# Field-pair tower: PSUM ring shared by bilinear products, transposes and dense layers; pair sums split into two half-height matmuls; finer phases and chunk sizes (1, 3, 4, 4, 4)

A Trainium2 kernel in raw Bass, reviewed for correctness before it was run.

## The reference

~~~python
import numpy as np
import jax
import jax.numpy as jnp
def _softmax(x, axis=-1):
    return jax.nn.softmax(x, axis=axis)
def _gelu(x):
    return jax.nn.gelu(x, approximate=True)
def _silu(x):
    return jax.nn.silu(x)
def _sigmoid(x):
    return jax.nn.sigmoid(x)
def _layernorm(x, axis=-1, eps=1e-05):
    m = jnp.mean(x, axis=axis, keepdims=True)
    v = jnp.var(x, axis=axis, keepdims=True)
    return (x - m) / jnp.sqrt(v + eps)
def _scatter_add(tgt, idx, src, axis=0):
    return tgt.at[idx].add(src)
def _segment_sum(src, seg, n):
    return jax.ops.segment_sum(src, seg, n)
kernel_name = 'mk_dlrm_tower_d1_rec_r8_edc466'
def setup_inputs(seed: int=0):
    np.random.seed(seed)
    _w = jnp.asarray
    def _rec_inputs():
        import jax
        import jax.numpy as jnp
        _tk = jax.random.key(seed)
        dense_ctx = jax.random.normal(jax.random.fold_in(_tk, 190), (2048, 16), jnp.float32)
        ids = jnp.stack([jax.random.randint(jax.random.fold_in(_tk, 200 + f), (2048,), 0, v, jnp.int32) for f, v in enumerate([12500, 1000, 12500, 1250, 1250, 12500, 12500, 12500, 1250, 1000, 12500, 12500, 1000, 1250, 125000, 12500, 12500, 1250, 12500, 1250, 1000, 125000, 1000, 12500, 1250, 1000, 12500, 1000, 1250, 12500, 12500, 12500])], axis=1)
        tbl_0 = 0.05 * jax.random.normal(jax.random.fold_in(_tk, 500 + 0), (12500, 64), jnp.float32)
        tbl_1 = 0.05 * jax.random.normal(jax.random.fold_in(_tk, 500 + 1), (1000, 64), jnp.float32)
        tbl_2 = 0.05 * jax.random.normal(jax.random.fold_in(_tk, 500 + 2), (12500, 64), jnp.float32)
        tbl_3 = 0.05 * jax.random.normal(jax.random.fold_in(_tk, 500 + 3), (1250, 64), jnp.float32)
        tbl_4 = 0.05 * jax.random.normal(jax.random.fold_in(_tk, 500 + 4), (1250, 64), jnp.float32)
        tbl_5 = 0.05 * jax.random.normal(jax.random.fold_in(_tk, 500 + 5), (12500, 64), jnp.float32)
        tbl_6 = 0.05 * jax.random.normal(jax.random.fold_in(_tk, 500 + 6), (12500, 64), jnp.float32)
        tbl_7 = 0.05 * jax.random.normal(jax.random.fold_in(_tk, 500 + 7), (12500, 64), jnp.float32)
        tbl_8 = 0.05 * jax.random.normal(jax.random.fold_in(_tk, 500 + 8), (1250, 64), jnp.float32)
        tbl_9 = 0.05 * jax.random.normal(jax.random.fold_in(_tk, 500 + 9), (1000, 64), jnp.float32)
        tbl_10 = 0.05 * jax.random.normal(jax.random.fold_in(_tk, 500 + 10), (12500, 64), jnp.float32)
        tbl_11 = 0.05 * jax.random.normal(jax.random.fold_in(_tk, 500 + 11), (12500, 64), jnp.float32)
        tbl_12 = 0.05 * jax.random.normal(jax.random.fold_in(_tk, 500 + 12), (1000, 64), jnp.float32)
        tbl_13 = 0.05 * jax.random.normal(jax.random.fold_in(_tk, 500 + 13), (1250, 64), jnp.float32)
        tbl_14 = 0.05 * jax.random.normal(jax.random.fold_in(_tk, 500 + 14), (125000, 64), jnp.float32)
        tbl_15 = 0.05 * jax.random.normal(jax.random.fold_in(_tk, 500 + 15), (12500, 64), jnp.float32)
        tbl_16 = 0.05 * jax.random.normal(jax.random.fold_in(_tk, 500 + 16), (12500, 64), jnp.float32)
        tbl_17 = 0.05 * jax.random.normal(jax.random.fold_in(_tk, 500 + 17), (1250, 64), jnp.float32)
        tbl_18 = 0.05 * jax.random.normal(jax.random.fold_in(_tk, 500 + 18), (12500, 64), jnp.float32)
        tbl_19 = 0.05 * jax.random.normal(jax.random.fold_in(_tk, 500 + 19), (1250, 64), jnp.float32)
        tbl_20 = 0.05 * jax.random.normal(jax.random.fold_in(_tk, 500 + 20), (1000, 64), jnp.float32)
        tbl_21 = 0.05 * jax.random.normal(jax.random.fold_in(_tk, 500 + 21), (125000, 64), jnp.float32)
        tbl_22 = 0.05 * jax.random.normal(jax.random.fold_in(_tk, 500 + 22), (1000, 64), jnp.float32)
        tbl_23 = 0.05 * jax.random.normal(jax.random.fold_in(_tk, 500 + 23), (12500, 64), jnp.float32)
        tbl_24 = 0.05 * jax.random.normal(jax.random.fold_in(_tk, 500 + 24), (1250, 64), jnp.float32)
        tbl_25 = 0.05 * jax.random.normal(jax.random.fold_in(_tk, 500 + 25), (1000, 64), jnp.float32)
        tbl_26 = 0.05 * jax.random.normal(jax.random.fold_in(_tk, 500 + 26), (12500, 64), jnp.float32)
        tbl_27 = 0.05 * jax.random.normal(jax.random.fold_in(_tk, 500 + 27), (1000, 64), jnp.float32)
        tbl_28 = 0.05 * jax.random.normal(jax.random.fold_in(_tk, 500 + 28), (1250, 64), jnp.float32)
        tbl_29 = 0.05 * jax.random.normal(jax.random.fold_in(_tk, 500 + 29), (12500, 64), jnp.float32)
        tbl_30 = 0.05 * jax.random.normal(jax.random.fold_in(_tk, 500 + 30), (12500, 64), jnp.float32)
        tbl_31 = 0.05 * jax.random.normal(jax.random.fold_in(_tk, 500 + 31), (12500, 64), jnp.float32)
        _rk = jax.random.fold_in(_tk, 7)
        W_top1 = 0.0606339 * jax.random.normal(jax.random.fold_in(_tk, 801), (272, 512), jnp.float32)
        W_top2 = 0.0441942 * jax.random.normal(jax.random.fold_in(_tk, 802), (512, 256), jnp.float32)
        W_top3 = 0.0625 * jax.random.normal(jax.random.fold_in(_tk, 803), (256, 1), jnp.float32)
        b_top1 = jnp.zeros((512,), jnp.float32)
        b_top2 = jnp.zeros((256,), jnp.float32)
        return (dense_ctx, ids, tbl_0, tbl_1, tbl_2, tbl_3, tbl_4, tbl_5, tbl_6, tbl_7, tbl_8, tbl_9, tbl_10, tbl_11, tbl_12, tbl_13, tbl_14, tbl_15, tbl_16, tbl_17, tbl_18, tbl_19, tbl_20, tbl_21, tbl_22, tbl_23, tbl_24, tbl_25, tbl_26, tbl_27, tbl_28, tbl_29, tbl_30, tbl_31, W_top1, b_top1, W_top2, b_top2, W_top3)
    dense_ctx, ids, tbl_0, tbl_1, tbl_2, tbl_3, tbl_4, tbl_5, tbl_6, tbl_7, tbl_8, tbl_9, tbl_10, tbl_11, tbl_12, tbl_13, tbl_14, tbl_15, tbl_16, tbl_17, tbl_18, tbl_19, tbl_20, tbl_21, tbl_22, tbl_23, tbl_24, tbl_25, tbl_26, tbl_27, tbl_28, tbl_29, tbl_30, tbl_31, W_top1, b_top1, W_top2, b_top2, W_top3 = _rec_inputs()
    def _L0_rec_setup():
        import jax, jax.numpy as jnp
        import numpy as np
        EMB_DIM = 64
        NUM_FIELDS = 32
        NUM_PAIRS = NUM_FIELDS * (NUM_FIELDS - 1) // 2
        D1 = 256
        BATCH = 256
        key = jax.random.key(seed)
        k1, k2, k3 = jax.random.split(key, 3)
        feat_emb = jax.random.normal(k1, (BATCH, NUM_FIELDS, EMB_DIM), dtype=jnp.float32)
        lim_k = float(np.sqrt(6.0 / (EMB_DIM + EMB_DIM)))
        kernel = jax.random.uniform(k2, (EMB_DIM, NUM_PAIRS, EMB_DIM), minval=-lim_k, maxval=lim_k, dtype=jnp.float32)
        lim_w = float(np.sqrt(6.0 / (NUM_PAIRS + D1)))
        W = jax.random.uniform(k3, (D1, NUM_PAIRS), minval=-lim_w, maxval=lim_w, dtype=jnp.float32)
        b = jnp.zeros((D1,), dtype=jnp.float32)
        return {'feat_emb': feat_emb, 'kernel': kernel, 'W': W, 'b': b}
    _L0_rec_all = _L0_rec_setup()
    _L0_rec_in = {k: v for k, v in _L0_rec_all.items() if k in ('kernel', 'W', 'b')}
    del _L0_rec_all
    return {'dense_ctx': dense_ctx, 'ids': ids, 'tbl_0': tbl_0, 'tbl_1': tbl_1, 'tbl_2': tbl_2, 'tbl_3': tbl_3, 'tbl_4': tbl_4, 'tbl_5': tbl_5, 'tbl_6': tbl_6, 'tbl_7': tbl_7, 'tbl_8': tbl_8, 'tbl_9': tbl_9, 'tbl_10': tbl_10, 'tbl_11': tbl_11, 'tbl_12': tbl_12, 'tbl_13': tbl_13, 'tbl_14': tbl_14, 'tbl_15': tbl_15, 'tbl_16': tbl_16, 'tbl_17': tbl_17, 'tbl_18': tbl_18, 'tbl_19': tbl_19, 'tbl_20': tbl_20, 'tbl_21': tbl_21, 'tbl_22': tbl_22, 'tbl_23': tbl_23, 'tbl_24': tbl_24, 'tbl_25': tbl_25, 'tbl_26': tbl_26, 'tbl_27': tbl_27, 'tbl_28': tbl_28, 'tbl_29': tbl_29, 'tbl_30': tbl_30, 'tbl_31': tbl_31, 'W_top1': W_top1, 'b_top1': b_top1, 'W_top2': W_top2, 'b_top2': b_top2, 'W_top3': W_top3, 'L0_rec_kernel': _L0_rec_in['kernel'], 'L0_rec_W': _L0_rec_in['W'], 'L0_rec_b': _L0_rec_in['b']}
def reference(dense_ctx, ids, tbl_0, tbl_1, tbl_2, tbl_3, tbl_4, tbl_5, tbl_6, tbl_7, tbl_8, tbl_9, tbl_10, tbl_11, tbl_12, tbl_13, tbl_14, tbl_15, tbl_16, tbl_17, tbl_18, tbl_19, tbl_20, tbl_21, tbl_22, tbl_23, tbl_24, tbl_25, tbl_26, tbl_27, tbl_28, tbl_29, tbl_30, tbl_31, W_top1, b_top1, W_top2, b_top2, W_top3, L0_rec_kernel, L0_rec_W, L0_rec_b):
    import jax
    import jax.numpy as jnp
    def _L0_rec_ref(feat_emb, kernel, W, b):
        import jax, jax.numpy as jnp
        import numpy as np
        EMB_DIM = 64
        NUM_FIELDS = 32
        NUM_PAIRS = NUM_FIELDS * (NUM_FIELDS - 1) // 2
        D1 = 256
        BATCH = 256
        num_fields = feat_emb.shape[1]
        rows, cols = np.triu_indices(num_fields, k=1)
        p = feat_emb[:, rows, :]
        q = feat_emb[:, cols, :]
        pij = jnp.einsum('bpe,dpe,bpd->bp', p, kernel, q)
        return pij @ W.T + b
    e = jnp.stack([tbl_0[ids[:, 0]], tbl_1[ids[:, 1]], tbl_2[ids[:, 2]], tbl_3[ids[:, 3]], tbl_4[ids[:, 4]], tbl_5[ids[:, 5]], tbl_6[ids[:, 6]], tbl_7[ids[:, 7]], tbl_8[ids[:, 8]], tbl_9[ids[:, 9]], tbl_10[ids[:, 10]], tbl_11[ids[:, 11]], tbl_12[ids[:, 12]], tbl_13[ids[:, 13]], tbl_14[ids[:, 14]], tbl_15[ids[:, 15]], tbl_16[ids[:, 16]], tbl_17[ids[:, 17]], tbl_18[ids[:, 18]], tbl_19[ids[:, 19]], tbl_20[ids[:, 20]], tbl_21[ids[:, 21]], tbl_22[ids[:, 22]], tbl_23[ids[:, 23]], tbl_24[ids[:, 24]], tbl_25[ids[:, 25]], tbl_26[ids[:, 26]], tbl_27[ids[:, 27]], tbl_28[ids[:, 28]], tbl_29[ids[:, 29]], tbl_30[ids[:, 30]], tbl_31[ids[:, 31]]], axis=1)
    z = _L0_rec_ref(e, L0_rec_kernel, L0_rec_W, L0_rec_b)
    z = z.reshape(z.shape[0], -1)
    h = jnp.concatenate([z, dense_ctx], axis=1)
    h = jnp.maximum(h @ W_top1 + b_top1, 0.0)
    h = jnp.maximum(h @ W_top2 + b_top2, 0.0)
    y = h @ W_top3
    return y
_drawn_inputs = setup_inputs
def setup_inputs(seed=0):
    import zlib
    import numpy as np
    out = dict(_drawn_inputs(seed))
    spreads = {'b_top1': (0.0, 0.1), 'b_top2': (0.0, 0.1), 'L0_rec_b': (0.0, 0.1)}
    factors = {'tbl_0': 3.315,
     'tbl_1': 3.028,
     'tbl_2': 3.277,
     'tbl_3': 3.129,
     'tbl_4': 3.495,
     'tbl_5': 3.306,
     'tbl_6': 3.106,
     'tbl_7': 3.179,
     'tbl_8': 3.274,
     'tbl_9': 2.909,
     'tbl_10': 3.265,
     'tbl_11': 3.041,
     'tbl_12': 3.141,
     'tbl_13': 3.235,
     'tbl_14': 3.106,
     'tbl_15': 3.204,
     'tbl_16': 3.382,
     'tbl_17': 3.158,
     'tbl_18': 3.296,
     'tbl_19': 2.921,
     'tbl_20': 3.072,
     'tbl_21': 3.363,
     'tbl_22': 3.569,
     'tbl_23': 2.911,
     'tbl_24': 3.365,
     'tbl_25': 2.944,
     'tbl_26': 3.168,
     'tbl_27': 3.373,
     'tbl_28': 3.32,
     'tbl_29': 3.346,
     'tbl_30': 3.191,
     'tbl_31': 3.218}
    for name, (base, spread) in spreads.items():
        noise = np.random.default_rng([zlib.crc32(name.encode()), seed]).standard_normal(out[name].shape)
        drawn = base * np.exp(spread * noise) if base else spread * noise
        out[name] = jnp.asarray(drawn.astype(out[name].dtype))
    for name, factor in factors.items():
        out[name] = (out[name] * factor).astype(out[name].dtype)
    return out
~~~

## The kernel before

This version passed the check below.

~~~python
from contextlib import ExitStack
import concourse.bass as bass
from concourse import mybir
NUM_FIELDS = 32
EMB = 64
BATCH = 2048
DENSE = 16
D1 = 256
H1 = 512
H2 = 256
P = 128
COLS = 512
DOUBLES = NUM_FIELDS // 2
CHUNK_TILES = (2, 2, 4, 4, 4)
CHUNKS = [(sum(CHUNK_TILES[:i]), tiles) for i, tiles in enumerate(CHUNK_TILES)]
NCHUNKS = len(CHUNKS)
assert sum(CHUNK_TILES) * P == BATCH
SLOTS = []
for _m in range(1, DOUBLES):
    SLOTS += [(_m, _j) for _j in range(_m)]
    if _m % 4 == 3:
        SLOTS += [(_m - 2, None), (_m, None)]
NSLOTS = len(SLOTS)
FIRST_SLOT = {m: SLOTS.index((m, 0)) for m in range(1, DOUBLES)}
SLOT_BLOCK = []
BLOCKS = []
for _m, _j in SLOTS:
    SLOT_BLOCK.append(len(BLOCKS))
    BLOCKS += [(_m, None, 0)] if _j is None else [(_m, _j, 0), (_m, _j, 1)]
NBLOCKS = len(BLOCKS)
NQUADS = NBLOCKS // 4
assert NBLOCKS == 248
GROUP_QUADS = 16
NGROUPS = -(-NQUADS // GROUP_QUADS)
PHASE = 4
NPHASES = NSLOTS // PHASE
RING = 3
PROD_BLOCKS = 16
PROD_QUADS = PROD_BLOCKS // 4
TURNS_AHEAD = 4
SPARE_AT = 2 * (NQUADS - (NGROUPS - 1) * GROUP_QUADS)
SPARE = 32 - SPARE_AT
assert 4 * SPARE == DENSE
LAYER_TERMS = [NGROUPS] * 4 + [4] * 2 + [2]
NOUTS = len(LAYER_TERMS)
H1_OUTS, H2_OUTS = 4, 6
FIRST_LAYER_PHASE = 2
K_PIECES = [(1, 3), (4, 5), (6, 7), (8, 9), (10, 11), (12, 13), (14, 14), (15, 15)]
def row_slots(m):
    return [s for s, (row, j) in enumerate(SLOTS) if row == m and j is not None]
def piece_range(piece):
    first, last = K_PIECES[piece]
    start = FIRST_SLOT[first]
    end = FIRST_SLOT[last + 1] if last + 1 < DOUBLES else NSLOTS
    return start, end
def piece_of(s):
    return next(n for n in range(len(K_PIECES)) if piece_range(n)[0] <= s < piece_range(n)[1])
def last_slot_of_double(j):
    return max(s for s, (m, p) in enumerate(SLOTS) if j in (m, p) or (p is None and j == m - 1))
LAST_SLOT = [last_slot_of_double(j) for j in range(DOUBLES)]
def pair_index(r, c):
    return r * NUM_FIELDS - r * (r + 1) // 2 + c - r - 1
def block_pairs(n):
    m, j, half = BLOCKS[n]
    if j is None:
        return (2 * m, 2 * m + 1), (2 * m - 2, 2 * m - 1)
    return (2 * j, 2 * m + half), (2 * j + 1, 2 * m + half)
def sum_rows():
    rows = [0] * (NGROUPS * P)
    for n in range(NBLOCKS):
        quad = n // 4
        at = quad // GROUP_QUADS * P + n % 4 * 32 + 2 * (quad % GROUP_QUADS)
        rows[at:at + 2] = [pair_index(*pair) for pair in block_pairs(n)]
    return rows
def quads_done(phase):
    if phase < 0:
        return 0
    if phase >= NPHASES - 1:
        return NQUADS
    return SLOT_BLOCK[(phase + 1) * PHASE] // 4
def program():
    steps = [("fold", 0, 0)]
    steps += [("turn", 0, j) for j in range(TURNS_AHEAD)]
    for i in range(NCHUNKS):
        for phase in range(NPHASES):
            steps += [("slot", i, s) for s in range(phase * PHASE, (phase + 1) * PHASE)]
            if i == 0:
                turned = [j for j in range(TURNS_AHEAD, DOUBLES) if FIRST_SLOT[j] // PHASE - 1 == phase]
            else:
                turned = [TURNS_AHEAD + phase] if TURNS_AHEAD + phase < DOUBLES else []
            steps += [("turn", i, j) for j in turned]
            if i + 1 < NCHUNKS and phase >= NPHASES - TURNS_AHEAD:
                steps.append(("turn", i + 1, phase - NPHASES + TURNS_AHEAD))
            if phase == 0 and i > 0:
                steps += [("sum", i - 1, q) for q in range(quads_done(NPHASES - 2), NQUADS)]
            steps += [("sum", i, q) for q in range(quads_done(phase - 2), quads_done(phase - 1))]
            if i > 0 and 0 <= phase - FIRST_LAYER_PHASE < NOUTS:
                steps.append(("layer", i - 1, phase - FIRST_LAYER_PHASE))
    steps += [("sum", NCHUNKS - 1, q) for q in range(quads_done(NPHASES - 2), NQUADS)]
    steps += [("layer", NCHUNKS - 1, k) for k in range(NOUTS)]
    return steps
PROGRAM = program()
SHARED = [step for step in PROGRAM if step[0] in ("turn", "layer")]
SHARED_USE = {step: n for n, step in enumerate(SHARED)}
def turns_before(n):
    return sum(step[0] == "turn" for step in SHARED[:n])
def layers_before(n):
    return sum(step[0] == "layer" for step in SHARED[:n])
TURN_USE = {step[1:]: n for n, step in enumerate(step for step in SHARED if step[0] == "turn")}
def wait(engine, semaphore, count):
    if count > 0:
        engine.wait_ge(semaphore, count)
def build(nc, tables, ids, dense_t, k_slots, w_cols, l0_b, w_top1, b_top1, w_top2, b_top2, w_top3, out):
    fp32 = mybir.dt.float32
    i32 = mybir.dt.int32
    u32 = mybir.dt.uint32
    ALU = mybir.AluOpType
    ACT = mybir.ActivationFunctionType
    with ExitStack() as ctx:
        def sb(name, shape, dt=fp32):
            return ctx.enter_context(nc.sbuf_tensor(name, shape, dt))
        def psum(name, shape):
            return ctx.enter_context(nc.psum_tensor(name, shape, fp32))
        def sem(name):
            return ctx.enter_context(nc.semaphore(name))
        k_sb = sb("k_sb", [P, NSLOTS, P])
        emb = sb("emb", [P, DOUBLES, 4, 2, EMB])
        emb_t = sb("emb_t", [P, DOUBLES, COLS])
        prod = sb("prod", [P, PROD_BLOCKS, COLS])
        ids_sb = sb("ids_sb", [P, BATCH // P, NUM_FIELDS], i32)
        ident = sb("ident", [P, P])
        pair_sel = sb("pair_sel", [P, 62])
        w_comb_sb = sb("w_comb_sb", [P, NGROUPS, H1])
        b_comb_sb = sb("b_comb_sb", [P, H1 // P])
        w2_sb = sb("w2_sb", [P, H1 // P, H2])
        w3_sb = sb("w3_sb", [P, H2 // P])
        l0_b_sb = sb("l0_b_sb", [P, D1 // P])
        b1_sb = sb("b1_sb", [P, H1 // P])
        b2_sb = sb("b2_sb", [P, H2 // P])
        sums_sb = sb("sums_sb", [P, NGROUPS, COLS])
        h1_sb = sb("h1_sb", [P, H1 // P, COLS])
        h2_sb = sb("h2_sb", [P, H2 // P, COLS])
        y_sb = sb("y_sb", [1, BATCH])
        w_cols_sb, w1_sb = h1_sb[:, 0:D1 // P, :], h1_sb[:, D1 // P:, :]
        bilinear = psum("bilinear", [P, 2 * RING, COLS])
        sums = psum("sums", [P, COLS])
        shared = psum("shared", [P, COLS])
        s_ids = [sem(f"s_ids{n}") for n in range(2)]
        s_k = [sem(f"s_k{n}") for n in range(len(K_PIECES))]
        s_factors = sem("s_factors")
        s_weights = sem("s_weights")
        s_consts = sem("s_consts")
        s_ident = sem("s_ident")
        s_folded = sem("s_folded")
        s_folded_out = sem("s_folded_out")
        s_gathered = [sem(f"s_gathered{j}") for j in range(DOUBLES)]
        s_turned = sem("s_turned")
        s_emb_t = sem("s_emb_t")
        s_bilinear = sem("s_bilinear")
        s_prod = sem("s_prod")
        s_summed = sem("s_summed")
        s_sums_out = sem("s_sums_out")
        s_dense = sem("s_dense")
        s_layer = sem("s_layer")
        s_layer_out = sem("s_layer_out")
        s_stored = sem("s_stored")
        def cols(i):
            return CHUNKS[i][1] * P
        def gathered_count(i):
            return 32 * (CHUNKS[i][0] + CHUNKS[i][1])
        block = ctx.enter_context(nc.Block())
        @block.sync
        def _(sp):
            ids_by_tile = ids.rearrange("(t p) f -> p t f", p=P)
            first = CHUNK_TILES[0]
            sp.dma_start(ids_sb[:, 0:first, :], ids_by_tile[:, 0:first, :]).then_inc(s_ids[0], 16)
            for piece in range(len(K_PIECES)):
                start, end = piece_range(piece)
                sp.dma_start(k_sb[:, start:end, :], k_slots[:, start:end, :]).then_inc(s_k[piece], 16)
                if piece == 0:
                    sp.dma_start(ids_sb[:, first:, :], ids_by_tile[:, first:, :]).then_inc(s_ids[1], 16)
            for i in range(NCHUNKS):
                at = CHUNKS[i][0] * P
                sp.wait_ge(s_sums_out, (i + 1) * NGROUPS)
                for b in range(4):
                    sp.dma_start(sums_sb[32 * b + SPARE_AT:32 * (b + 1), NGROUPS - 1, 0:cols(i)],
                                 dense_t[b * SPARE:(b + 1) * SPARE, at:at + cols(i)]).then_inc(s_dense, 16)
            sp.wait_ge(s_layer_out, NCHUNKS * NOUTS)
            sp.dma_start(out, y_sb[:]).then_inc(s_stored, 16)
            sp.wait_ge(s_stored, 16)
        @block.gpsimd
        def _(pool):
            pool.wait_ge(s_ids[0], 16)
            for i, (start, tiles) in enumerate(CHUNKS):
                if i == 1:
                    pool.wait_ge(s_consts, 1)
                    pool.wait_ge(s_ids[1], 16)
                for j in range(DOUBLES):
                    if i > 0:
                        pool.wait_ge(s_turned, TURN_USE[i - 1, j] + 1)
                    for f in (2 * j, 2 * j + 1):
                        for t in range(tiles):
                            nc.gpsimd.indirect_dma_start(
                                emb[:, j, t, f % 2, :], None, tables[f],
                                bass.IndirectOffsetOnAxis(ap=ids_sb[:, start + t, f:f + 1].bitcast(u32), axis=0),
                            ).then_inc(s_gathered[j], 16)
                    if i == 0 and j == 0:
                        pool.wait_ge(s_consts, 1)
                        nc.gpsimd.affine_select(out=ident[:], in_=ident[:], compare_op=ALU.not_equal, fill=1.0,
                                                base=0, pattern=[[-1, P]], channel_multiplier=1).then_inc(s_ident, 1)
        @block.scalar
        def _(act):
            factors = (
                (w_cols_sb, w_cols.rearrange("(k p) n -> p k n", p=P)),
                (w1_sb, w_top1[0:D1, :].rearrange("(k p) n -> p k n", p=P)),
                (l0_b_sb[:], l0_b),
                (b1_sb[:], b_top1),
            )
            for dst, src in factors:
                act.dma_start(dst, src).then_inc(s_factors, 16)
            weights = [
                (w2_sb[:], w_top2.rearrange("(g p) n -> p g n", p=P)),
                (w3_sb[:], w_top3),
                (b2_sb[:], b_top2),
            ]
            for b in range(4):
                weights.append((w_comb_sb[32 * b + SPARE_AT:32 * (b + 1), NGROUPS - 1, :],
                                w_top1[D1 + b * SPARE:D1 + (b + 1) * SPARE, :]))
            for dst, src in weights:
                act.dma_start(dst, src).then_inc(s_weights, 16)
            def turn_out(i, j):
                act.wait_ge(s_turned, TURN_USE[i, j] + 1)
                if i > 0:
                    act.wait_ge(s_prod, (i - 1) * NSLOTS + LAST_SLOT[j] + 1)
                nc.scalar.activation(emb_t[:, j, 0:cols(i)], shared[:, 0:cols(i)], ACT.Copy).then_inc(s_emb_t, 1)
            def group_out(i, g):
                act.wait_ge(s_summed, i * NQUADS + min(GROUP_QUADS * (g + 1), NQUADS))
                wait(act, s_layer, (i - 1) * NOUTS + H1_OUTS)
                nc.scalar.activation(sums_sb[:, g, 0:cols(i)], sums[:, 0:cols(i)], ACT.Copy).then_inc(s_sums_out, 1)
            def layer_out(i, k):
                n = cols(i)
                act.wait_ge(s_layer, i * NOUTS + k + 1)
                if k < H1_OUTS:
                    nc.scalar.activation(h1_sb[:, k, 0:n], shared[:, 0:n], ACT.Relu,
                                         bias=b_comb_sb[:, k:k + 1]).then_inc(s_layer_out, 1)
                elif k < H2_OUTS:
                    m = k - H1_OUTS
                    nc.scalar.activation(h2_sb[:, m, 0:n], shared[:, 0:n], ACT.Relu,
                                         bias=b2_sb[:, m:m + 1]).then_inc(s_layer_out, 1)
                else:
                    at = CHUNKS[i][0] * P
                    nc.scalar.activation(y_sb[:, at:at + n], shared[0:1, 0:n], ACT.Copy).then_inc(s_layer_out, 1)
            for kind, i, which in PROGRAM:
                if kind == "turn":
                    turn_out(i, which)
                elif kind == "sum" and ((which + 1) % GROUP_QUADS == 0 or which == NQUADS - 1):
                    group_out(i, which // GROUP_QUADS)
                elif kind == "layer":
                    layer_out(i, which)
        @block.vector
        def _(dve):
            nc.vector.memset(ident[:], 0.0).then_inc(s_consts, 1)
            nc.vector.memset(pair_sel[:], 0.0).then_inc(s_consts, 1)
            dve.wait_ge(s_consts, 2)
            nc.vector.memset(pair_sel[0:EMB, 30:31], 1.0).then_inc(s_consts, 1)
            nc.vector.memset(pair_sel[EMB:P, 31:32], 1.0).then_inc(s_consts, 1)
            dve.wait_ge(s_factors, 16 * 4)
            dve.wait_ge(s_folded, 1)
            nc.vector.tensor_tensor(b_comb_sb[:], shared[:, 0:H1 // P], b1_sb[:], ALU.add).then_inc(s_folded_out, 1)
            for at, g in enumerate(reversed(range(NGROUPS))):
                dve.wait_ge(s_folded, at + 2)
                if g == NGROUPS - 1:
                    parts_out = [slice(32 * b, 32 * b + SPARE_AT) for b in range(4)]
                else:
                    parts_out = [slice(0, P)]
                for rows in parts_out:
                    last = nc.vector.tensor_copy(w_comb_sb[rows, g, :], bilinear[rows, g, :])
                last.then_inc(s_folded_out, 1)
            def multiply(i, s):
                m, j = SLOTS[s]
                n = cols(i)
                g = i * NSLOTS + s
                bank = 2 * (g % RING)
                quad = i * NQUADS + SLOT_BLOCK[s] // 4
                at = (i * NBLOCKS + SLOT_BLOCK[s]) % PROD_BLOCKS
                wait(dve, s_summed, quad - PROD_QUADS + 1)
                dve.wait_ge(s_bilinear, g + 1)
                if j is None:
                    nc.vector.tensor_tensor(prod[EMB:P, at, 0:n], bilinear[EMB:P, bank, 0:n],
                                            emb_t[EMB:P, m - 1, 0:n], ALU.mult)
                    last = nc.vector.tensor_tensor(prod[0:EMB, at, 0:n], bilinear[0:EMB, bank + 1, 0:n],
                                                   emb_t[0:EMB, m, 0:n], ALU.mult)
                else:
                    last = nc.vector.tensor_tensor(prod[:, at:at + 2, 0:n], bilinear[:, bank:bank + 2, 0:n],
                                                   emb_t[:, j:j + 1, 0:n].to_broadcast([P, 2, n]), ALU.mult)
                last.then_inc(s_prod, 1)
            for kind, i, which in PROGRAM:
                if kind == "slot":
                    multiply(i, which)
        @block.tensor
        def _(pe):
            def fold():
                pe.wait_ge(s_factors, 16 * 4)
                for m in range(H1 // P):
                    for k in range(D1 // P):
                        last = nc.tensor.matmul(shared[:, m:m + 1], w1_sb[:, k, m * P:(m + 1) * P],
                                                l0_b_sb[:, k:k + 1], start=k == 0, stop=k == D1 // P - 1)
                last.then_inc(s_folded, 1)
                for g in reversed(range(NGROUPS)):
                    for k in range(D1 // P):
                        last = nc.tensor.matmul(bilinear[:, g, :], w_cols_sb[:, k, g * P:(g + 1) * P], w1_sb[:, k, :],
                                                start=k == 0, stop=k == D1 // P - 1)
                    last.then_inc(s_folded, 1)
                pe.wait_ge(s_consts, 4)
                pe.wait_ge(s_ident, 1)
                pe.wait_ge(s_folded_out, 1 + NGROUPS)
            def shared_bank_free(use):
                wait(pe, s_emb_t, turns_before(use))
                wait(pe, s_layer_out, layers_before(use))
            def turn(i, j):
                shared_bank_free(SHARED_USE["turn", i, j])
                pe.wait_ge(s_gathered[j], gathered_count(i))
                for t in range(CHUNKS[i][1]):
                    last = nc.tensor.transpose(shared[:, t * P:(t + 1) * P], emb[:, j, t, :, :], ident[:])
                last.then_inc(s_turned, 1)
            def slot(i, s):
                m, j = SLOTS[s]
                n = cols(i)
                g = i * NSLOTS + s
                bank = 2 * (g % RING)
                if i == 0 and (s == 0 or piece_of(s) != piece_of(s - 1)):
                    pe.wait_ge(s_k[piece_of(s)], 16)
                if j == 0:
                    pe.wait_ge(s_emb_t, TURN_USE[i, m] + 1)
                wait(pe, s_prod, g - RING + 1)
                low = m if j is not None else m - 1
                nc.tensor.matmul(bilinear[:, bank, 0:n], k_sb[0:EMB, s, :], emb_t[0:EMB, low, 0:n],
                                 start=True, stop=True)
                nc.tensor.matmul(bilinear[:, bank + 1, 0:n], k_sb[EMB:P, s, :], emb_t[EMB:P, m, 0:n],
                                 start=True, stop=True).then_inc(s_bilinear, 1)
            def slot_of_block(n):
                return max(s for s in range(NSLOTS) if SLOT_BLOCK[s] <= n)
            def sum_quad(i, quad):
                n = cols(i)
                group, pos = divmod(quad, GROUP_QUADS)
                if pos == 0:
                    wait(pe, s_sums_out, i * NGROUPS + group)
                pe.wait_ge(s_prod, i * NSLOTS + slot_of_block(4 * quad + 3) + 1)
                at = (i * NBLOCKS + 4 * quad) % PROD_BLOCKS
                for b in range(4):
                    last = nc.tensor.matmul(sums[32 * b:32 * b + 32, 0:n], pair_sel[:, 30 - 2 * pos:62 - 2 * pos],
                                            prod[:, at + b, 0:n], start=pos == 0,
                                            stop=pos == GROUP_QUADS - 1 or quad == NQUADS - 1,
                                            tile_position=(0, 32 * b))
                last.then_inc(s_summed, 1)
            def layer(i, k):
                n = cols(i)
                if i == 0 and k == 0:
                    pe.wait_ge(s_weights, 16 * 7)
                shared_bank_free(SHARED_USE["layer", i, k])
                if k < H1_OUTS:
                    pe.wait_ge(s_sums_out, (i + 1) * NGROUPS)
                elif k < H2_OUTS:
                    pe.wait_ge(s_layer_out, i * NOUTS + H1_OUTS)
                else:
                    pe.wait_ge(s_layer_out, i * NOUTS + H2_OUTS)
                for term in range(LAYER_TERMS[k]):
                    if k < H1_OUTS:
                        if term == NGROUPS - 1:
                            pe.wait_ge(s_dense, (i + 1) * (16 * 4))
                        weights, x = w_comb_sb[:, term, k * P:(k + 1) * P], sums_sb[:, term, 0:n]
                    elif k < H2_OUTS:
                        weights, x = w2_sb[:, term, (k - H1_OUTS) * P:(k - H1_OUTS + 1) * P], h1_sb[:, term, 0:n]
                    else:
                        weights, x = w3_sb[:, term:term + 1], h2_sb[:, term, 0:n]
                    last = nc.tensor.matmul(shared[0:weights.shape[1], 0:n], weights, x,
                                            start=term == 0, stop=term == LAYER_TERMS[k] - 1)
                last.then_inc(s_layer, 1)
            for kind, i, which in PROGRAM:
                if kind == "fold":
                    fold()
                elif kind == "turn":
                    turn(i, which)
                elif kind == "slot":
                    slot(i, which)
                elif kind == "sum":
                    sum_quad(i, which)
                elif kind == "layer":
                    layer(i, which)
def kernel(**inputs):
    import numpy as np
    import concourse.bacc as bacc
    from concourse.bass_utils import run_bass_kernel_spmd
    nc = bacc.Bacc("TRN2", target_bir_lowering=False, num_devices=1)
    arrays = {}
    def give(name, a):
        a = np.ascontiguousarray(a)
        arrays[name] = a
        return nc.dram_tensor(name, a.shape, mybir.dt.from_np(a.dtype), kind="ExternalInput").ap()
    def columns(v):
        return np.asarray(v).reshape(-1, P).T
    tables = [give(f"table_{f}", inputs[f"tbl_{f}"]) for f in range(NUM_FIELDS)]
    ids = give("ids", inputs["ids"])
    dense_t = give("dense_t", np.asarray(inputs["dense_ctx"]).T)
    k = np.asarray(inputs["L0_rec_kernel"])
    operands = np.zeros((2, EMB, NSLOTS, 2, EMB), k.dtype)
    for s, (m, j) in enumerate(SLOTS):
        if j is None:
            operands[0, :, s, 1] = k[:, pair_index(2 * m - 2, 2 * m - 1), :].T
            operands[1, :, s, 0] = k[:, pair_index(2 * m, 2 * m + 1), :]
        else:
            for half in range(2):
                for r in range(2):
                    operands[half, :, s, r] = k[:, pair_index(2 * j + r, 2 * m + half), :]
    k_slots = give("k_slots", operands.reshape(P, NSLOTS, P))
    w_cols = give("w_cols", np.asarray(inputs["L0_rec_W"])[:, sum_rows()])
    l0_b = give("l0_b", columns(inputs["L0_rec_b"]))
    w_top1 = give("w_top1", inputs["W_top1"])
    b_top1 = give("b_top1", columns(inputs["b_top1"]))
    w_top2 = give("w_top2", inputs["W_top2"])
    b_top2 = give("b_top2", columns(inputs["b_top2"]))
    w_top3 = give("w_top3", columns(inputs["W_top3"]))
    out = nc.dram_tensor("out", (1, BATCH), mybir.dt.float32, kind="ExternalOutput").ap()
    build(nc, tables, ids, dense_t, k_slots, w_cols, l0_b, w_top1, b_top1, w_top2, b_top2, w_top3, out)
    r = run_bass_kernel_spmd(nc, [arrays], core_ids=[0])
    return np.asarray(r.results[0]["out"]).reshape(BATCH, 1)
~~~

## The change

The change frees the separate PSUM bank for transposes and dense layers by letting slots, turns and layers take turns in one ring of three bank pairs. The freed bank becomes a second accumulator bank for pair sums. Bilinear matmuls are cut into 64-row by 32-column tiles, and pair sums run as 64-row tiles with one bank per half. Phases shrink to two slots and sums lag by two phases. The first chunk shrinks to one tile so that compute starts sooner.

~~~diff
--- before.py
+++ after.py
@@ -10,9 +10,9 @@
 H2 = 256
 P = 128
 COLS = 512
 DOUBLES = NUM_FIELDS // 2
-CHUNK_TILES = (2, 2, 4, 4, 4)
+CHUNK_TILES = (1, 3, 4, 4, 4)
 CHUNKS = [(sum(CHUNK_TILES[:i]), tiles) for i, tiles in enumerate(CHUNK_TILES)]
 NCHUNKS = len(CHUNKS)
 assert sum(CHUNK_TILES) * P == BATCH
 SLOTS = []
@@ -29,23 +29,28 @@
     BLOCKS += [(_m, None, 0)] if _j is None else [(_m, _j, 0), (_m, _j, 1)]
 NBLOCKS = len(BLOCKS)
 NQUADS = NBLOCKS // 4
 assert NBLOCKS == 248
-GROUP_QUADS = 16
+GROUP_QUADS = 32
+HALVES = 2
+QUARTER = 32
 NGROUPS = -(-NQUADS // GROUP_QUADS)
-PHASE = 4
+PHASE = 2
 NPHASES = NSLOTS // PHASE
+TURN_EVERY = 2
 RING = 3
+SUM_LAG = 2
 PROD_BLOCKS = 16
 PROD_QUADS = PROD_BLOCKS // 4
 TURNS_AHEAD = 4
-SPARE_AT = 2 * (NQUADS - (NGROUPS - 1) * GROUP_QUADS)
+SPARE_AT = NQUADS - (NGROUPS - 1) * GROUP_QUADS
 SPARE = 32 - SPARE_AT
-assert 4 * SPARE == DENSE
-LAYER_TERMS = [NGROUPS] * 4 + [4] * 2 + [2]
+assert HALVES * 4 * SPARE == DENSE
+NSUMS = NGROUPS * HALVES
+LAYER_TERMS = [NSUMS] * 4 + [4] * 2 + [2]
 NOUTS = len(LAYER_TERMS)
 H1_OUTS, H2_OUTS = 4, 6
-FIRST_LAYER_PHASE = 2
+FIRST_LAYER_PHASE = 4
 K_PIECES = [(1, 3), (4, 5), (6, 7), (8, 9), (10, 11), (12, 13), (14, 14), (15, 15)]
 def row_slots(m):
     return [s for s, (row, j) in enumerate(SLOTS) if row == m and j is not None]
 def piece_range(piece):
@@ -65,13 +70,13 @@
     if j is None:
         return (2 * m, 2 * m + 1), (2 * m - 2, 2 * m - 1)
     return (2 * j, 2 * m + half), (2 * j + 1, 2 * m + half)
 def sum_rows():
-    rows = [0] * (NGROUPS * P)
+    rows = [0] * (NSUMS * P)
     for n in range(NBLOCKS):
         quad = n // 4
-        at = quad // GROUP_QUADS * P + n % 4 * 32 + 2 * (quad % GROUP_QUADS)
-        rows[at:at + 2] = [pair_index(*pair) for pair in block_pairs(n)]
+        for half, pair in enumerate(block_pairs(n)):
+            rows[(quad // GROUP_QUADS * HALVES + half) * P + n % 4 * 32 + quad % GROUP_QUADS] = pair_index(*pair)
     return rows
 def quads_done(phase):
     if phase < 0:
         return 0
@@ -86,28 +91,31 @@
             steps += [("slot", i, s) for s in range(phase * PHASE, (phase + 1) * PHASE)]
             if i == 0:
                 turned = [j for j in range(TURNS_AHEAD, DOUBLES) if FIRST_SLOT[j] // PHASE - 1 == phase]
             else:
-                turned = [TURNS_AHEAD + phase] if TURNS_AHEAD + phase < DOUBLES else []
+                turn = TURNS_AHEAD + phase // TURN_EVERY
+                turned = [turn] if phase % TURN_EVERY == TURN_EVERY - 1 and turn < DOUBLES else []
             steps += [("turn", i, j) for j in turned]
-            if i + 1 < NCHUNKS and phase >= NPHASES - TURNS_AHEAD:
-                steps.append(("turn", i + 1, phase - NPHASES + TURNS_AHEAD))
-            if phase == 0 and i > 0:
-                steps += [("sum", i - 1, q) for q in range(quads_done(NPHASES - 2), NQUADS)]
-            steps += [("sum", i, q) for q in range(quads_done(phase - 2), quads_done(phase - 1))]
-            if i > 0 and 0 <= phase - FIRST_LAYER_PHASE < NOUTS:
-                steps.append(("layer", i - 1, phase - FIRST_LAYER_PHASE))
-    steps += [("sum", NCHUNKS - 1, q) for q in range(quads_done(NPHASES - 2), NQUADS)]
+            turn = (phase - NPHASES) // TURN_EVERY + TURNS_AHEAD
+            if i + 1 < NCHUNKS and phase % TURN_EVERY == TURN_EVERY - 1 and turn >= 0:
+                steps.append(("turn", i + 1, turn))
+            if phase < SUM_LAG and i > 0:
+                late = range(quads_done(NPHASES - 1 + phase - SUM_LAG), quads_done(NPHASES + phase - SUM_LAG))
+                steps += [("sum", i - 1, q) for q in late]
+            done = range(quads_done(phase - SUM_LAG - 1), quads_done(phase - SUM_LAG))
+            steps += [("sum", i, q) for q in done]
+            k = (phase - FIRST_LAYER_PHASE) // TURN_EVERY
+            if i > 0 and phase % TURN_EVERY == TURN_EVERY - 1 and 0 <= k < NOUTS:
+                steps.append(("layer", i - 1, k))
+    steps += [("sum", NCHUNKS - 1, q) for q in range(quads_done(NPHASES - 1 - SUM_LAG), NQUADS)]
     steps += [("layer", NCHUNKS - 1, k) for k in range(NOUTS)]
     return steps
 PROGRAM = program()
-SHARED = [step for step in PROGRAM if step[0] in ("turn", "layer")]
-SHARED_USE = {step: n for n, step in enumerate(SHARED)}
-def turns_before(n):
-    return sum(step[0] == "turn" for step in SHARED[:n])
-def layers_before(n):
-    return sum(step[0] == "layer" for step in SHARED[:n])
-TURN_USE = {step[1:]: n for n, step in enumerate(step for step in SHARED if step[0] == "turn")}
+RING_USES = [step for step in PROGRAM if step[0] in ("slot", "turn", "layer")]
+RING_USE = {step: n for n, step in enumerate(RING_USES)}
+TURN_USE = {step[1:]: n for n, step in enumerate(step for step in PROGRAM if step[0] == "turn")}
+def ring_bank(kind, i, which):
+    return 2 * (RING_USE[kind, i, which] % RING)
 def wait(engine, semaphore, count):
     if count > 0:
         engine.wait_ge(semaphore, count)
 def build(nc, tables, ids, dense_t, k_slots, w_cols, l0_b, w_top1, b_top1, w_top2, b_top2, w_top3, out):
@@ -128,24 +136,23 @@
         emb_t = sb("emb_t", [P, DOUBLES, COLS])
         prod = sb("prod", [P, PROD_BLOCKS, COLS])
         ids_sb = sb("ids_sb", [P, BATCH // P, NUM_FIELDS], i32)
         ident = sb("ident", [P, P])
-        pair_sel = sb("pair_sel", [P, 62])
-        w_comb_sb = sb("w_comb_sb", [P, NGROUPS, H1])
+        row_sel = sb("row_sel", [P, 63])
+        w_comb_sb = sb("w_comb_sb", [P, NSUMS, H1])
         b_comb_sb = sb("b_comb_sb", [P, H1 // P])
         w2_sb = sb("w2_sb", [P, H1 // P, H2])
         w3_sb = sb("w3_sb", [P, H2 // P])
         l0_b_sb = sb("l0_b_sb", [P, D1 // P])
         b1_sb = sb("b1_sb", [P, H1 // P])
         b2_sb = sb("b2_sb", [P, H2 // P])
-        sums_sb = sb("sums_sb", [P, NGROUPS, COLS])
+        sums_sb = sb("sums_sb", [P, NSUMS, COLS])
         h1_sb = sb("h1_sb", [P, H1 // P, COLS])
         h2_sb = sb("h2_sb", [P, H2 // P, COLS])
         y_sb = sb("y_sb", [1, BATCH])
         w_cols_sb, w1_sb = h1_sb[:, 0:D1 // P, :], h1_sb[:, D1 // P:, :]
         bilinear = psum("bilinear", [P, 2 * RING, COLS])
-        sums = psum("sums", [P, COLS])
-        shared = psum("shared", [P, COLS])
+        sums = psum("sums", [P, HALVES, COLS])
         s_ids = [sem(f"s_ids{n}") for n in range(2)]
         s_k = [sem(f"s_k{n}") for n in range(len(K_PIECES))]
         s_factors = sem("s_factors")
         s_weights = sem("s_weights")
@@ -180,11 +187,12 @@
                 if piece == 0:
                     sp.dma_start(ids_sb[:, first:, :], ids_by_tile[:, first:, :]).then_inc(s_ids[1], 16)
             for i in range(NCHUNKS):
                 at = CHUNKS[i][0] * P
-                sp.wait_ge(s_sums_out, (i + 1) * NGROUPS)
-                for b in range(4):
-                    sp.dma_start(sums_sb[32 * b + SPARE_AT:32 * (b + 1), NGROUPS - 1, 0:cols(i)],
+                sp.wait_ge(s_sums_out, (i + 1) * NSUMS)
+                for b in range(8):
+                    row = 32 * (b % 4) + SPARE_AT
+                    sp.dma_start(sums_sb[row:row + SPARE, NSUMS - HALVES + b // 4, 0:cols(i)],
                                  dense_t[b * SPARE:(b + 1) * SPARE, at:at + cols(i)]).then_inc(s_dense, 16)
             sp.wait_ge(s_layer_out, NCHUNKS * NOUTS)
             sp.dma_start(out, y_sb[:]).then_inc(s_stored, 16)
             sp.wait_ge(s_stored, 16)
@@ -222,35 +230,40 @@
                 (w2_sb[:], w_top2.rearrange("(g p) n -> p g n", p=P)),
                 (w3_sb[:], w_top3),
                 (b2_sb[:], b_top2),
             ]
-            for b in range(4):
-                weights.append((w_comb_sb[32 * b + SPARE_AT:32 * (b + 1), NGROUPS - 1, :],
+            for b in range(8):
+                row = 32 * (b % 4) + SPARE_AT
+                weights.append((w_comb_sb[row:row + SPARE, NSUMS - HALVES + b // 4, :],
                                 w_top1[D1 + b * SPARE:D1 + (b + 1) * SPARE, :]))
             for dst, src in weights:
                 act.dma_start(dst, src).then_inc(s_weights, 16)
             def turn_out(i, j):
                 act.wait_ge(s_turned, TURN_USE[i, j] + 1)
                 if i > 0:
                     act.wait_ge(s_prod, (i - 1) * NSLOTS + LAST_SLOT[j] + 1)
-                nc.scalar.activation(emb_t[:, j, 0:cols(i)], shared[:, 0:cols(i)], ACT.Copy).then_inc(s_emb_t, 1)
+                nc.scalar.activation(emb_t[:, j, 0:cols(i)], bilinear[:, ring_bank("turn", i, j), 0:cols(i)],
+                                     ACT.Copy).then_inc(s_emb_t, 1)
             def group_out(i, g):
                 act.wait_ge(s_summed, i * NQUADS + min(GROUP_QUADS * (g + 1), NQUADS))
                 wait(act, s_layer, (i - 1) * NOUTS + H1_OUTS)
-                nc.scalar.activation(sums_sb[:, g, 0:cols(i)], sums[:, 0:cols(i)], ACT.Copy).then_inc(s_sums_out, 1)
+                for half in range(HALVES):
+                    nc.scalar.activation(sums_sb[:, g * HALVES + half, 0:cols(i)], sums[:, half, 0:cols(i)],
+                                         ACT.Copy).then_inc(s_sums_out, 1)
             def layer_out(i, k):
                 n = cols(i)
+                source = bilinear[:, ring_bank("layer", i, k), 0:n]
                 act.wait_ge(s_layer, i * NOUTS + k + 1)
                 if k < H1_OUTS:
-                    nc.scalar.activation(h1_sb[:, k, 0:n], shared[:, 0:n], ACT.Relu,
+                    nc.scalar.activation(h1_sb[:, k, 0:n], source, ACT.Relu,
                                          bias=b_comb_sb[:, k:k + 1]).then_inc(s_layer_out, 1)
                 elif k < H2_OUTS:
                     m = k - H1_OUTS
-                    nc.scalar.activation(h2_sb[:, m, 0:n], shared[:, 0:n], ACT.Relu,
+                    nc.scalar.activation(h2_sb[:, m, 0:n], source, ACT.Relu,
                                          bias=b2_sb[:, m:m + 1]).then_inc(s_layer_out, 1)
                 else:
                     at = CHUNKS[i][0] * P
-                    nc.scalar.activation(y_sb[:, at:at + n], shared[0:1, 0:n], ACT.Copy).then_inc(s_layer_out, 1)
+                    nc.scalar.activation(y_sb[:, at:at + n], source[0:1, :], ACT.Copy).then_inc(s_layer_out, 1)
             for kind, i, which in PROGRAM:
                 if kind == "turn":
                     turn_out(i, which)
                 elif kind == "sum" and ((which + 1) % GROUP_QUADS == 0 or which == NQUADS - 1):
@@ -259,18 +272,17 @@
                     layer_out(i, which)
         @block.vector
         def _(dve):
             nc.vector.memset(ident[:], 0.0).then_inc(s_consts, 1)
-            nc.vector.memset(pair_sel[:], 0.0).then_inc(s_consts, 1)
+            nc.vector.memset(row_sel[:], 0.0).then_inc(s_consts, 1)
             dve.wait_ge(s_consts, 2)
-            nc.vector.memset(pair_sel[0:EMB, 30:31], 1.0).then_inc(s_consts, 1)
-            nc.vector.memset(pair_sel[EMB:P, 31:32], 1.0).then_inc(s_consts, 1)
+            nc.vector.memset(row_sel[:, 31:32], 1.0).then_inc(s_consts, 1)
             dve.wait_ge(s_factors, 16 * 4)
             dve.wait_ge(s_folded, 1)
-            nc.vector.tensor_tensor(b_comb_sb[:], shared[:, 0:H1 // P], b1_sb[:], ALU.add).then_inc(s_folded_out, 1)
-            for at, g in enumerate(reversed(range(NGROUPS))):
+            nc.vector.tensor_tensor(b_comb_sb[:], bilinear[:, NSUMS, 0:H1 // P], b1_sb[:], ALU.add).then_inc(s_folded_out, 1)
+            for at, g in enumerate(reversed(range(NSUMS))):
                 dve.wait_ge(s_folded, at + 2)
-                if g == NGROUPS - 1:
+                if g >= NSUMS - HALVES:
                     parts_out = [slice(32 * b, 32 * b + SPARE_AT) for b in range(4)]
                 else:
                     parts_out = [slice(0, P)]
                 for rows in parts_out:
@@ -279,9 +291,9 @@
             def multiply(i, s):
                 m, j = SLOTS[s]
                 n = cols(i)
                 g = i * NSLOTS + s
-                bank = 2 * (g % RING)
+                bank = ring_bank("slot", i, s)
                 quad = i * NQUADS + SLOT_BLOCK[s] // 4
                 at = (i * NBLOCKS + SLOT_BLOCK[s]) % PROD_BLOCKS
                 wait(dve, s_summed, quad - PROD_QUADS + 1)
                 dve.wait_ge(s_bilinear, g + 1)
@@ -302,79 +314,92 @@
             def fold():
                 pe.wait_ge(s_factors, 16 * 4)
                 for m in range(H1 // P):
                     for k in range(D1 // P):
-                        last = nc.tensor.matmul(shared[:, m:m + 1], w1_sb[:, k, m * P:(m + 1) * P],
+                        last = nc.tensor.matmul(bilinear[:, NSUMS, m:m + 1], w1_sb[:, k, m * P:(m + 1) * P],
                                                 l0_b_sb[:, k:k + 1], start=k == 0, stop=k == D1 // P - 1)
                 last.then_inc(s_folded, 1)
-                for g in reversed(range(NGROUPS)):
+                for g in reversed(range(NSUMS)):
                     for k in range(D1 // P):
                         last = nc.tensor.matmul(bilinear[:, g, :], w_cols_sb[:, k, g * P:(g + 1) * P], w1_sb[:, k, :],
                                                 start=k == 0, stop=k == D1 // P - 1)
                     last.then_inc(s_folded, 1)
-                pe.wait_ge(s_consts, 4)
+                pe.wait_ge(s_consts, 3)
                 pe.wait_ge(s_ident, 1)
-                pe.wait_ge(s_folded_out, 1 + NGROUPS)
-            def shared_bank_free(use):
-                wait(pe, s_emb_t, turns_before(use))
-                wait(pe, s_layer_out, layers_before(use))
+                pe.wait_ge(s_folded_out, 1 + NSUMS)
+            def ring_free(kind, i, which):
+                use = RING_USE[kind, i, which] - RING
+                if use < 0:
+                    return
+                kind, i, which = RING_USES[use]
+                if kind == "slot":
+                    pe.wait_ge(s_prod, i * NSLOTS + which + 1)
+                elif kind == "turn":
+                    pe.wait_ge(s_emb_t, TURN_USE[i, which] + 1)
+                else:
+                    pe.wait_ge(s_layer_out, i * NOUTS + which + 1)
             def turn(i, j):
-                shared_bank_free(SHARED_USE["turn", i, j])
+                ring_free("turn", i, j)
                 pe.wait_ge(s_gathered[j], gathered_count(i))
                 for t in range(CHUNKS[i][1]):
-                    last = nc.tensor.transpose(shared[:, t * P:(t + 1) * P], emb[:, j, t, :, :], ident[:])
+                    last = nc.tensor.transpose(bilinear[:, ring_bank("turn", i, j), t * P:(t + 1) * P],
+                                               emb[:, j, t, :, :], ident[:])
                 last.then_inc(s_turned, 1)
             def slot(i, s):
                 m, j = SLOTS[s]
                 n = cols(i)
-                g = i * NSLOTS + s
-                bank = 2 * (g % RING)
+                bank = ring_bank("slot", i, s)
                 if i == 0 and (s == 0 or piece_of(s) != piece_of(s - 1)):
                     pe.wait_ge(s_k[piece_of(s)], 16)
                 if j == 0:
                     pe.wait_ge(s_emb_t, TURN_USE[i, m] + 1)
-                wait(pe, s_prod, g - RING + 1)
+                ring_free("slot", i, s)
                 low = m if j is not None else m - 1
-                nc.tensor.matmul(bilinear[:, bank, 0:n], k_sb[0:EMB, s, :], emb_t[0:EMB, low, 0:n],
-                                 start=True, stop=True)
-                nc.tensor.matmul(bilinear[:, bank + 1, 0:n], k_sb[EMB:P, s, :], emb_t[EMB:P, m, 0:n],
-                                 start=True, stop=True).then_inc(s_bilinear, 1)
+                for row, double in ((0, low), (EMB, m)):
+                    for col in range(0, P, QUARTER):
+                        last = nc.tensor.matmul(bilinear[col:col + QUARTER, bank + row // EMB, 0:n],
+                                                k_sb[row:row + EMB, s, col:col + QUARTER],
+                                                emb_t[row:row + EMB, double, 0:n], start=True, stop=True,
+                                                tile_position=(row, col))
+                last.then_inc(s_bilinear, 1)
             def slot_of_block(n):
                 return max(s for s in range(NSLOTS) if SLOT_BLOCK[s] <= n)
             def sum_quad(i, quad):
                 n = cols(i)
                 group, pos = divmod(quad, GROUP_QUADS)
                 if pos == 0:
-                    wait(pe, s_sums_out, i * NGROUPS + group)
+                    wait(pe, s_sums_out, i * NSUMS + group * HALVES)
                 pe.wait_ge(s_prod, i * NSLOTS + slot_of_block(4 * quad + 3) + 1)
                 at = (i * NBLOCKS + 4 * quad) % PROD_BLOCKS
-                for b in range(4):
-                    last = nc.tensor.matmul(sums[32 * b:32 * b + 32, 0:n], pair_sel[:, 30 - 2 * pos:62 - 2 * pos],
-                                            prod[:, at + b, 0:n], start=pos == 0,
-                                            stop=pos == GROUP_QUADS - 1 or quad == NQUADS - 1,
-                                            tile_position=(0, 32 * b))
+                for half in range(HALVES):
+                    rows = slice(half * EMB, (half + 1) * EMB)
+                    for b in range(4):
+                        last = nc.tensor.matmul(sums[32 * b:32 * b + 32, half, 0:n], row_sel[rows, 31 - pos:63 - pos],
+                                                prod[rows, at + b, 0:n], start=pos == 0,
+                                                stop=pos == GROUP_QUADS - 1 or quad == NQUADS - 1,
+                                                tile_position=(half * EMB, 32 * b))
                 last.then_inc(s_summed, 1)
             def layer(i, k):
                 n = cols(i)
                 if i == 0 and k == 0:
-                    pe.wait_ge(s_weights, 16 * 7)
-                shared_bank_free(SHARED_USE["layer", i, k])
+                    pe.wait_ge(s_weights, 16 * 11)
+                ring_free("layer", i, k)
                 if k < H1_OUTS:
-                    pe.wait_ge(s_sums_out, (i + 1) * NGROUPS)
+                    pe.wait_ge(s_sums_out, (i + 1) * NSUMS)
                 elif k < H2_OUTS:
                     pe.wait_ge(s_layer_out, i * NOUTS + H1_OUTS)
                 else:
                     pe.wait_ge(s_layer_out, i * NOUTS + H2_OUTS)
                 for term in range(LAYER_TERMS[k]):
                     if k < H1_OUTS:
-                        if term == NGROUPS - 1:
-                            pe.wait_ge(s_dense, (i + 1) * (16 * 4))
+                        if term == NSUMS - HALVES:
+                            pe.wait_ge(s_dense, (i + 1) * (16 * 8))
                         weights, x = w_comb_sb[:, term, k * P:(k + 1) * P], sums_sb[:, term, 0:n]
                     elif k < H2_OUTS:
                         weights, x = w2_sb[:, term, (k - H1_OUTS) * P:(k - H1_OUTS + 1) * P], h1_sb[:, term, 0:n]
                     else:
                         weights, x = w3_sb[:, term:term + 1], h2_sb[:, term, 0:n]
-                    last = nc.tensor.matmul(shared[0:weights.shape[1], 0:n], weights, x,
+                    last = nc.tensor.matmul(bilinear[0:weights.shape[1], ring_bank("layer", i, k), 0:n], weights, x,
                                             start=term == 0, stop=term == LAYER_TERMS[k] - 1)
                 last.then_inc(s_layer, 1)
             for kind, i, which in PROGRAM:
                 if kind == "fold":
~~~

## The check

The check is the build for the chip, then a run in the instruction-level simulator with its race detector on. The run must end, and the outputs must be finite and agree with the reference within bounds. The ways it can end:

A. it passes
B. a data race: two accesses to the same memory (SBUF, PSUM or DRAM) that nothing orders, a PSUM bank conflict among them
C. a semaphore race: a wait that different increments can meet, or an increment or clear that is not ordered with a wait and can change what the wait sees
D. deadlock or hang: instructions wait on each other for ever, whether the build finds the cycle, the simulator stops, or the run times out
E. NaN or inf turns up in an output or on the way
F. wrong values: finite, but they differ from the reference by more than the check allows
G. a read of memory that was never written or still holds another tile's data, or an access out of bounds
H. the build refuses the kernel: no space, an operand or instruction that the hardware rules do not allow, or a check of the builder such as low-precision accumulation
I. the chip stops the program with an error

## The review, before the run

**Sizes.** `SLOTS` gives 128 slots, 248 blocks and 62 quads. `GROUP_QUADS = 32` gives 2 groups, `NSUMS` 4, `SPARE_AT` 30 and `SPARE` 2, so 2·4·2 = 16 = `DENSE`. PSUM is 6 + 2 = 8 banks. SBUF stays near 203 KiB per partition, with `row_sel` only one column wider than `pair_sel`.

**Ring, the place that deserves the least trust.**
- Use n takes banks `2 * (RING_USE % RING)` and its neighbour. `ring_free` waits for the consumer of use n−3: `s_prod` for a slot, `s_emb_t` for a turn, `s_layer_out` for a layer.
- DVE and ACT raise each count once per step in `PROGRAM` order, so `i * NSLOTS + which + 1`, `TURN_USE + 1` and `i * NOUTS + which + 1` are exact.
- If use n−3 was a turn, the odd bank was last used at n−6 or earlier. TensorE had already waited on that.
- The fold writes banks 0–3 and bank 4 (`NSUMS`). TensorE waits for `1 + NSUMS` = 5 `s_folded_out`, and DVE gives 1 + 4.

**Prod ring and deadlock.**
- `multiply` needs quad−4 summed. Before phase p+1, the sums issued reach `SLOT_BLOCK[2p-2]//4`. Slot 2p+3 lies at most 10 blocks further, so its quad is at most 3 ahead, which suffices.
- Across chunks, 60 sums are issued after phase 63 and slots 0–1 need 59. Phase 1 needs 60 and has 61. Phase 2 needs 61 and has 62.
- The late ranges (60 to 61, then 61 to 62) and the final range join without gap or overlap.
- Every wait therefore points backwards in `PROGRAM`.

**Turns.**
- In chunk 0, double j from 4 on is turned in the phase before `FIRST_SLOT[j]`. Later chunks turn j = 4 at phase 1 (needed at phase 4) and j = 15 at phase 23.
- Next-chunk turns 0–3 fall at phases 57, 59, 61 and 63. Their `LAST_SLOT` values are 111–114, already issued.
- `TURN_USE` rises with j, so the single wait at `j == 0` covers lower doubles.
- Gathers still wait for `s_turned`. Counts are 32 per tile, so chunks 0 and 1 wait for 32 and 128.

**Sums.**
- Each group raises `s_sums_out` twice. A new group waits for `i * NSUMS + group * HALVES`, and SP and the layers wait for `(i + 1) * NSUMS`.
- `group_out` waits for the previous chunk's four first-layer outputs. Those come at phases 5–11, well before quad 31.
- Half 0 always writes `sums` bank 0 from row tile 0, and half 1 writes bank 1 from row tile 64. Slots likewise keep row tile 64 on the odd bank. The PSUM page of the Trainium skill warns of different row tiles writing one bank and quadrant; that does not happen here.
- `start` clears per bank and quadrant, and each `(half, b)` owns one.

**Dense and weights.** Eight dense DMAs match `16 * 8`, waited at term 2. The next eight follow `s_sums_out`, which follows `s_layer`, so counts cannot mix. Weights are 3 + 8 = 11. `s_consts` reaches 3.

**Indices.** `row_sel[:, 31-pos:63-pos]` puts its one in column pos. `sum_rows` uses `(group*2+half)*128 + n%4*32 + quad%32`, which is the same row. Rows 30–31 of group 1 accumulate zero, then take dense data in `sums_sb`; `w_comb_sb` takes the matching W_top1 rows. DVE copies only rows 0–29 there, so its writes and the DMAs are disjoint.

**Uninitialised reads.** Transposes and layers fill exactly the columns read. Solo slots write both halves of `prod`.

**Build rules.** Tiles of 64×32 at `(row, col)` agree with the operands' start partitions. The earlier code already used 128×32 and 64×128 tiles; 64×32 is the one new form. A single increment on the last tile is the earlier pattern too.

**Numerics.** All fp32, with only the summation split changed.

A 88%, B 3%, C 1%, D 2%, E 0.5%, F 2%, G 0.5%, H 2.5%, I 0.5%

Forecast: A

## The result

The version passed the check. It also gave the right result on a Trainium2 chip.

## Which parts matter

Each of these was run through the same check:

- the change without its part at lines 146 to 235 (from `sums = psum("sums", [P, COLS])`) of the kernel before: was refused by the build ("IndexError: too many indices for AP: access pattern is 2-dimensional, but 3 were indexed /   line 447, in kernel: build(nc, tables, ids, dense_t, k_slots, w_cols, l0_b, w_top1, b_top1, w_top2, b_top2, w_top3, out) /   line 219, in build: @block.scalar")

## Why

**The ring, where three kinds of step share six banks.** Every slot, turn and layer takes the next use number in `RING_USES`, and its bank pair is `2 * (RING_USE[kind, i, which] % RING)`. Before TensorE writes, `ring_free` looks up the step three uses earlier and waits on the engine that empties that kind: `s_prod` for a slot, `s_emb_t` for a turn, `s_layer_out` for a layer. DVE and ACT walk the same `PROGRAM`, so each count equals a position among its steps of that kind.

Keeping the old slot wait, `wait(pe, s_prod, g - RING + 1)`, would have broken this (not run). The four first turns are uses 0 to 3 and slot 0 is use 4, so slot 2 is use 6 on bank 0, last used by turn 3. For slot 2 the old count is 2 − 3 + 1 = 0, which is no wait. Slot 2 is `(2, 1)`, so the `j == 0` wait does not cover it either. TensorE could write bank 0 while ACT still copied turn 3 out. The new code waits for `s_emb_t` to reach 4.

**The product ring against the sum lag.** `multiply` waits for `quad - PROD_QUADS + 1` sums. After phase p, the sums issued in a chunk reach q = `SLOT_BLOCK[2p-2] // 4`. Slot 2p+3 starts at most 10 blocks later, so at most quad q+3, which needs q sums. At the chunk seam, 60 sums stand before slots 0 and 1, which need 59. The `late` ranges add quads 60 and 61 in phases 0 and 1.

A lag of 5 with the same 16 blocks would hang (not run). After phase p the sums would reach `SLOT_BLOCK[2p-8] // 4`, and away from solo slots, slot 2p lies four quads on and needs one sum more. In TensorE's code slot 2p+3 stands before the sums of phase p+1. There TensorE would wait for the product of slot 2p or a later one, while DVE waited at slot 2p for a sum that stands behind that wait.

**The two sum banks.** One group now raises `s_sums_out` twice. The waits follow: `i * NSUMS + group * HALVES` before a new group, `(i + 1) * NSUMS` before the dense rows and layers. A left-over `i * NGROUPS + group` would let chunk 0's second group start at count 1, with ACT still copying half 1 (not run).

**Row tiles.** Tiles at row 0 write the even ring bank or `sums` half 0. Tiles at row 64 write the odd bank or half 1. The Trainium skill, "PSUM — Partial Sum Buffer", says different row tiles writing one bank and quadrant at once raise an error or give wrong sums, and that `start` clears a bank × quadrant. Here each tile of a slot, and each `(half, b)` accumulation, has its own bank and quadrant.

**Indices.** `row_sel[rows, 31 - pos:63 - pos]` puts its one in column `pos`, and `sum_rows` files the pair under the same row and half. Group 1 fills rows 0 to 29 of each quadrant. The eight dense and eight weight pieces fill rows 30 and 31, matched by `16 * 8` and `16 * 11`.

**What the runs settle.** The version passed the check and was right on a chip. The one run with a part left out was refused with "too many indices for AP: access pattern is 2-dimensional, but 3 were indexed", in the scalar block. That fits `sums[:, half, 0:cols(i)]` meeting the old two-dimensional `sums`. It shows the declaration and its users belong together and nothing about ordering. No run dropped a wait, so which waits are strictly needed rests on the counts above.

## On a chip

A simulator pass by itself leaves open whether 64×32 tiles that may overlap in the array collide in a PSUM bank on silicon; nothing shown says how far the simulator models that. The PSUM page of the Trainium skill describes the hazard, the code keeps each row tile in its own bank, and the chip run gave the right result. No timing was shown, so any gain in speed is open.

## The review in hindsight

The forecast was right. What decided it was treating the ring as one sequence of uses: "`ring_free` waits for the consumer of use n−3: `s_prod` for a slot, `s_emb_t` for a turn, `s_layer_out` for a layer", followed by the check that the odd bank is safe after a turn, which fills only the even one. A layer, which the review did not name there, is the same case.

The second deciding step was the arithmetic on the product ring. "Slot 2p+3 lies at most 10 blocks further, so its quad is at most 3 ahead, which suffices" holds, and the chunk seam was counted separately with 60, 61 and 62 sums. That bound has no spare quad, which the review did not say. TensorE can in fact issue the next sums before slot 2p+3 is multiplied, so the real order has some room.

The review singled out the one new tile form, 64×32, and left 2.5% for a refusal by the build; the build accepted it. It did not mention that `w_cols_sb` and `w1_sb` lie inside `h1_sb`. That area is unchanged and safe, because ACT's activations write `h1_sb` only after `s_layer`, which TensorE raises after the fold.

## What to carry to other kernels

When several kinds of work come to share one buffer ring, number every use in one common order and wait on the consumer of the use that last held the same place; a count of one kind alone no longer names the holder. When work is delayed against a ring, bound the delay in ring places, and count the seam between outer trips separately. When one event becomes two increments, recheck every wait on that semaphore. Matmuls on different row tiles that may overlap should write different PSUM banks or quadrants.
